# A change to a kernel

A Trainium2 kernel in raw Bass. Each change is traced through the code before it is run; then its result is given, and at the end why.

## The inputs

From the reference program:

~~~python
kernel_name = 'mk_seq_preln_d4_jaxref_r8_9cc96e'
~~~

The reference program's inputs, by name, type and shape:

~~~text
L0_attn_x: float32 [1, 1024, 256]
L0_attn_qn_g: float32 [256]
L0_attn_qn_b: float32 [256]
L0_attn_kvn_g: float32 [256]
L0_attn_kvn_b: float32 [256]
L0_attn_Wq: float32 [256, 256]
L0_attn_bq: float32 [256]
L0_attn_Wkv: float32 [256, 512]
L0_attn_bkv: float32 [512]
L0_attn_Wo: float32 [256, 256]
L0_attn_bo: float32 [256]
L0_attn_ln_g: float32 [16]
L0_attn_ln_b: float32 [16]
L0_ffn_W1: float32 [1024, 256]
L0_ffn_W2: float32 [256, 1024]
L0_ffn_W3: float32 [1024, 256]
L1_attn_WQ_w: float32 [256, 256]
L1_attn_WQ_b: float32 [256]
L1_attn_WK_w: float32 [256, 256]
L1_attn_WK_b: float32 [256]
L1_attn_WV_w: float32 [256, 256]
L1_attn_WV_b: float32 [256]
L1_attn_WO_w: float32 [256, 256]
L1_attn_WO_b: float32 [256]
L1_ffn_w_gate: float32 [256, 1024]
L1_ffn_w_up: float32 [256, 1024]
L1_ffn_w_down: float32 [1024, 256]
L2_attn_W: float32 [512, 256]
L2_attn_b: float32 [512]
L2_ffn_gate_w: float32 [256, 8]
L2_ffn_w_gate_up: float32 [8, 256, 1024]
L2_ffn_w_down: float32 [8, 512, 256]
L2_ffn_shared_gate_up: float32 [256, 1024]
L2_ffn_shared_down: float32 [512, 256]
L3_attn_wq: float32 [256, 256]
L3_attn_wk: float32 [256, 256]
L3_attn_wv: float32 [256, 256]
L3_attn_wo: float32 [256, 256]
L3_ffn_w_gate_up: float32 [2048, 256]
L3_ffn_w_proj: float32 [256, 1024]
~~~

## The kernel

This version passes the check below. Parts that the changes do not touch are left out, as marked.

~~~python
from contextlib import ExitStack
import numpy as np
import concourse.bass as bass
from concourse import mybir
P = 128
N = 1024
D = 256
T = N // P
KD = D // P
H = 1024
HEADS = 16
HD = D // HEADS
GROUPS = 4
GH = HEADS // GROUPS
NSLOT = 6
STK = NSLOT * HD
MP = 3
CH = 512
NC = N // CH
E = 8
# ... lines 21 to 26 left out
AX = mybir.AxisListType
class Chain:
    def __init__(self, eng, sem):
        self.eng, self.sem, self.n, self.base = eng, sem, 0, 0
    def step(self, ins):
        self.n += 1
        ins.then_inc(self.sem, 1)
        self.eng.wait_ge(self.sem, self.base + self.n)
class Mem:
    pass
SPLIT = ((0, 0), (0, 1), (1, 0))
EXACT = ((0, 0), (0, 1))
def products(n):
    steps = [(k, b, a) for k in range(KD) for b, a in (SPLIT if n == 2 else ((0, 0),))]
    return [step + (i == 0, i == len(steps) - 1) for i, step in enumerate(steps)]
def weight_parts(pool, raw, parts, ready, chain_sem):
    pool.wait_ge(*ready)
    pool.tensor_copy(parts[0][:], raw).then_inc(chain_sem, 1)
    pool.wait_ge(chain_sem, 1)
    pool.tensor_tensor(parts[1][:], raw, parts[0][:].bitcast(F32), ALU.subtract)
def sem(nc, own, name):
    own.append(nc.alloc_semaphore(name=name))
    return own[-1]
waiting_to_be_freed = []
def stage(work):
    def run(nc, ctx, *args, **kw):
        own = []
        work(nc, own, *args, **kw)
        for s in own:
            nc.gpsimd.sem_clear(s)
        for s in waiting_to_be_freed:
            nc.release_semaphore(s)
        waiting_to_be_freed[:] = own
# ... lines 60 to 66 stand in the diff
    tr_ready = sem(nc, ctx, tag + "_tr")
    evac_a = sem(nc, ctx, tag + "_evac_a")
    rounds = 2 if rotary_norm is not None else 1
# ... lines 70 to 76 stand in the diff
        std = sb("std", [P, T])
        warm = sb("warm", [P, 1])
        shift = sb("shift", [P, T // 2])
        length = sb("length", [P, T])
        ps = tmp.enter_context(nc.psum_tensor(tag + "ps", [P, 8, CH], F32))
        block = tmp.enter_context(nc.Block())
        PAIRS = T // 2
        BANKS = [(k, half) for half in range(2) for k in range(KD)]
        @block.vector
        def _(dve):
            count = 0
            def signal(ins):
                nonlocal count
                ins.then_inc(done, 1)
# ... lines 91 to 93 left out
            for r in range(rounds):
                a = m.x if r == 0 else xn
                for i in range(PAIRS + 3):
# ... lines 97 to 107 left out
                    if 2 <= i < PAIRS + 2:
                        q = i - 2
                        pair = slice(2 * q, 2 * q + 2)
# ... lines 111 to 179 left out
        def _(sp):
            for dst, src, s in loads:
                sp.dma_start(dst, src, allow_slow_non_contiguous=True).then_inc(s, 16)
        if side_work is not None:
            @block.gpsimd
            def _(pool):
                side_work(pool)
# ... lines 187 to 202 left out
def rotary_stage(nc, own, m, w, w_ready, xq, xk, bias, z):
    names = ("_mm", "_z", "_table", "_turn", "_centred", "_square", "_var", "_std", "_norm", "_vec", "_first")
    mm, z_s, table, turned, centred, squared, var_s, std_s, norm_s, vec, first = (sem(nc, own, "rot" + x) for x in names)
# ... lines 206 to 208 left out
    with ExitStack() as tmp:
        def sb(name, shape, dt=F32):
            return tmp.enter_context(nc.sbuf_tensor("rot" + name, shape, dt))
        raw = sb("raw", [P, T, NH2, HD])
        room = m.parts.bitcast(F32)
# ... lines 214 to 217 left out
        ps = tmp.enter_context(nc.psum_tensor("rotps", [P, T, CH], F32))
        block = tmp.enter_context(nc.Block())
# ... lines 220 to 225 left out
        def wide(a, c):
            return stat(a, c).unsqueeze(2).to_broadcast([P, CT * NH2, HD])
# ... lines 228 to 243 left out
            def take(c):
                dve.wait_ge(mm, (c + 1) * CT)
                i = ps[:, c * CT:c * CT + CT, :]
                dve.tensor_tensor(chunk(raw, c).rearrange("p t h d -> p t (h d)"), i,
                                  bias.unsqueeze(1).to_broadcast([P, CT, 2 * D]), ALU.add).then_inc(z_s, 1)
# ... lines 249 to 293 left out
        def _(pool):
            pool.wait_ge(table, 4)
            for c in range(1, CHUNKS):
                pool.wait_ge(z_s, c + 1)
                pool.tensor_tensor(pairs(cross, c, 0), pairs(raw, c, 1), table_of(sn, c, 0), ALU.mult).then_inc(turned, 1)
                pool.tensor_tensor(pairs(cross, c, 1), pairs(raw, c, 0), table_of(sn, c, 1), ALU.mult).then_inc(turned, 1)
                pool.tensor_tensor(chunk(z, c), chunk(raw, c), table_of(cc, c), ALU.mult).then_inc(turned, 1)
        @block.scalar
        def _(act):
            for i in range(CHUNKS + 1):
# ... lines 304 to 306 left out
                if i > 0:
                    act.wait_ge(var_s, i)
                    act.activation(stat(sd, i - 1), stat(var, i - 1), ACT.Sqrt, bias=m.eps5[:], scale=1.0 / HD)\
                       .then_inc(std_s, 1)
PARTS_OF = ((0, 0, 0, 1, 1, 2), (0, 1, 2, 0, 1, 0))
# ... lines 312 to 318 stand in the diff
    names = ("_full", "_whole", "_high", "_rest", "_mid", "_low", "_v_full")
    full, whole_s, high, rest_s, mid, low, v_full = (sem(nc, own, tag + x) for x in names)
    UNITS = [(f, w, c) for f in range(KD) for w in range(2) for c in range(NC)]
    with ExitStack() as tmp:
        parts = m.parts.rearrange("p (w f i n) -> p w f i n", w=2, f=KD, i=3)
        whole, rest = (tmp.enter_context(nc.sbuf_tensor(tag + n, [P, 2, CH], F32)) for n in ("whole", "rest"))
        ps = tmp.enter_context(nc.psum_tensor(tag + "ps", [P, len(UNITS), CH], F32))
        block = tmp.enter_context(nc.Block())
# ... lines 327 to 376 left out
        def _(pool):
            for u in range(len(UNITS)):
                pool.wait_ge(mid, u + 1)
                pool.tensor_tensor(part(u, 2), rest[:, u % 2, :], part(u, 1), ALU.subtract).then_inc(low, 1)
# ... lines 381 to 416 left out
def attention_stage(nc, ctx, m, tag, v_all, oT):
# ... lines 418 to 423 left out
    chain = sem(nc, ctx, tag + "_chain")
    NP = 8
    SB, TB = 3, 2
    with ExitStack() as tmp:
        def sb(name, shape, dt=F32):
            return tmp.enter_context(nc.sbuf_tensor(tag + name, shape, dt))
        def pb(name, shape, dt=F32):
# ... lines 431 to 433 left out
        mx = sb("mx", [P, T, 2])
# ... lines 435 to 441 left out
        block = tmp.enter_context(nc.Block())
# ... lines 443 to 557 left out
        def _(pool):
            for g in range(GROUPS):
                for kt in range(T):
                    if g > 0:
                        pool.wait_ge(pv_done, (g - 1) * NST + STEPS.index((NC - 1, kt)) + 1)
                    pool.tensor_copy(vg[:, kt, :, :], v_all[:, g, kt, :, :]).then_inc(v_ready, 1)
# ... lines 564 to 589 left out
        def _(sp):
            for n in range(2, 4):
                sp.wait_ge(m.written[n], 16)
            for g in range(1, GROUPS):
                sp.wait_ge(m.stacked, g * STACK_SIGNALS)
                for w in range(2):
                    read_stack(sp, m, g, w)
@stage
def out_stage(nc, ctx, m, tag, w, w_ready, bias, oT=None, att=None, turned=None):
    names = ("_tr1", "_norm", "_tr2", "_aT", "_mm", "_res", "_rz", "_had_mm", "_had_b", "_had_v", "_biased")
    tr1, norm, tr2, aT_s, mm, res, rzs, had_mm, had_b, had_v, biased = (sem(nc, ctx, tag + x) for x in names)
    with ExitStack() as tmp:
        def sb(name, shape, dt=F32):
            return tmp.enter_context(nc.sbuf_tensor(tag + name, shape, dt))
# ... lines 604 to 612 left out
        block = tmp.enter_context(nc.Block())
# ... lines 614 to 665 left out
        def _(dve):
            def normalise(t):
# ... lines 668 to 675 left out
            def add(t):
                dve.wait_ge(mm, t + 1)
                dve.tensor_tensor(m.x[:, t, :], ps3[:, t % 2, 0:D], m.x[:, t, :], ALU.add).then_inc(res, 1)
            if bias is not None:
                b = bias.unsqueeze(1).to_broadcast([P, T, D])
                dve.tensor_tensor(m.x[:], m.x[:], b, ALU.add).then_inc(biased, 1)
                dve.wait_ge(biased, 1)
            def butterflies(level):
# ... lines 684 to 690 left out
                dve.tensor_tensor(bv[:, :, 0, :], av[:, :, 0, :], av[:, :, 1, :], ALU.add).then_inc(had_v, 1)
                dve.tensor_tensor(bv[:, :, 1, :], av[:, :, 0, :], av[:, :, 1, :], ALU.subtract).then_inc(had_v, 1)
            for i in range(T + 2):
                if i < T and att is None:
                    normalise(i)
                if turned is not None and i in (2, 4, 6):
# ... lines 697 to 788 stand in the diff
    names = ("_gu", "_sg", "_h", "_hp", "_down", "_added", "_sq", "_acc", "_sum", "_rms", "_inv", "_hi", "_whi", "_wlo")
    gu, sgs, hs, hp, down, added, sqs, acc_s, sum_s, rms, inv, hi, whi, wlo = (sem(nc, ctx, tag + x) for x in names)
    U = NC * ft
    W = ft * P
    TC = CH // P
    OB = 1 if sums else 2
# ... lines 795 to 797 left out
    with ExitStack() as tmp:
        def sb(name, shape, dt=F32):
            return tmp.enter_context(nc.sbuf_tensor(tag + name, shape, dt))
        router = Router(nc, ctx, tmp, m, scale, tag + "router") if routed else None
        sg = sb("sg", [P, 2, CH])
# ... lines 803 to 809 left out
        ps_o = tmp.enter_context(nc.psum_tensor(tag + "ps_o", [P, OB, TC, D], F32))
        ps_q = tmp.enter_context(nc.psum_tensor(tag + "ps_q", [P, CH], F32)) if sums else None
        block = tmp.enter_context(nc.Block())
        def piece(a, f):
# ... lines 814 to 1000 left out
            def _(sp):
                loads(sp, wlo)
        if out is not None:
            @block.sync
            def _(sp):
                for c in range(NC):
                    sp.wait_ge(added, c + 1)
                    dst = out[0][c * CH:c * CH + CH, :].rearrange("(t p) d -> p t d", p=P)
                    sp.dma_start(dst, m.x[:, c * TC:(c + 1) * TC, :]).then_inc(out[1], 16)
                sp.wait_ge(out[1], 16 * NC)
        if side_work is not None:
            @block.gpsimd
            def _(pool):
                side_work(pool)
# ... lines 1015 to 1017 left out
    gu, sgs, hs, cast, keep, down, added, abss, cmps, cnt_s, whi, wlo, sel = (sem(nc, ctx, tag + x) for x in names)
    TC = CH // P
    NB = H // P // 4
    NU = NC * NB
    with ExitStack() as tmp:
        def sb(name, shape, dt=F32):
            return tmp.enter_context(nc.sbuf_tensor(tag + name, shape, dt))
        sg = sb("sg", [P, 2, CH])
# ... lines 1026 to 1032 left out
        ps_o = tmp.enter_context(nc.psum_tensor(tag + "ps_o", [P, 2, TC, D], F32))
        block = tmp.enter_context(nc.Block())
        PAIRS = {(0, 1): 0, (0, 2): 1, (1, 2): 3, (0, 3): 2, (1, 3): 4, (2, 3): 5}
# ... lines 1036 to 1177 left out
    mm, ga, sc, tr = (sem(nc, ctx, "rec_" + n) for n in ("mm", "ga", "sc", "tr"))
# ... lines 1179 to 1181 left out
        ps = tmp.enter_context(nc.psum_tensor("rec_ps", [P, 8, CH], F32))
        block = tmp.enter_context(nc.Block())
# ... lines 1184 to 1201 left out
        def _(act):
            for n, (f, c) in enumerate(ORDER):
                act.wait_ge(mm, n + 1)
                act.activation(gv[:, f, c * CH:c * CH + CH], ps[:, n, :], ACT.Sigmoid if f < 2 else ACT.Tanh,
                               bias=m.l2b[:, f:f + 1]).then_inc(ga, 1)
# ... lines 1207 to 1218 left out
def single_key_stage(nc, own, m, w, w_ready, att, blocks):
    names = ("mm", "ready", "chain", "ex", "used", "turned", "copied", "k_copied")
    mm, ready, chain, ex, used, turned, copied, k_copied = (sem(nc, own, "one_" + x) for x in names)
    RING = 3
    with ExitStack() as tmp:
        def sb(name, shape):
            return tmp.enter_context(nc.sbuf_tensor("one_" + name, shape, F32))
        s, mx, pr = (sb(n, [P, T, HEADS]) for n in ("s", "mx", "pr"))
        ps = tmp.enter_context(nc.psum_tensor("one_qkv", [P, RING, 2, CH], F32))
        ps_b = tmp.enter_context(nc.psum_tensor("one_blocks", [P, 2, N], BF16))
        block = tmp.enter_context(nc.Block())
# ... lines 1230 to 1269 left out
        def _(dve):
# ... lines 1271 to 1277 left out
            def weigh(t):
                dve.wait_ge(ex, t + 1)
                c.step(dve.tensor_reduce(s[:, t, :], pr[:, t, :].unsqueeze(2), AX.X, ALU.add))
                c.step(dve.reciprocal(s[:, t, :], s[:, t, :]))
                c.step(dve.tensor_tensor(pr[:, t, :], pr[:, t, :], s[:, t, :], ALU.mult))
                dve.tensor_tensor(heads(att[:, t, :]), heads(ps[:, t % RING, 1, 0:D]),
                                  pr[:, t, :].unsqueeze(2).to_broadcast([P, HEADS, HD]), ALU.mult).then_inc(used, 1)
# ... lines 1285 to 1289 left out
TERN = 2 * H * KD + D * H // P
TERN_STEPS = 8
PIECES = 6
class Ternary:
    G = 64
    def __init__(self, nc, stack, ctx, raw, w, ready):
        self.raw, self.w, self.ready = raw, w, ready
        self.size = TERN // PIECES
        self.done = ctx.enter_context(nc.semaphore("tern_done"))
# ... lines 1299 to 1313 stand in the diff
        if n == 0:
            dve.wait_ge(*self.ready)
            dve.tensor_copy(w, groups(self.raw)).then_inc(self.done, 1)
        elif n == 1:
            after(0)
            dve.tensor_reduce(self.total[:, :, 0], w, AX.X, ALU.add, apply_absolute_value=True).then_inc(self.done, 1)
        elif n == 2:
            after(0)
            dve.tensor_scalar(self.scale[:], self.total[:], 1.0 / G, 1e-8, ALU.mult, ALU.max).then_inc(self.done, 1)
            dve.scalar_tensor_tensor(out=self.a[:], in0=w, scalar=-1.0, in1=w, op0=ALU.mult, op1=ALU.max)
            after(1)
            dve.tensor_scalar(self.limit[:], self.scale[:], 257.0 / 512.0, None, ALU.mult).then_inc(self.done, 1)
        elif n == 3:
            after(1)
            dve.tensor_tensor(self.b[:], self.a[:], wide(self.limit), ALU.is_gt).then_inc(self.done, 1)
        elif n == 4:
            after(1)
            dve.tensor_tensor(self.a[:], self.b[:], wide(self.scale), ALU.mult).then_inc(self.done, 1)
        elif n == 5:
            after(1)
            dve.scalar_tensor_tensor(out=bits(self.b[:]), in0=bits(w), scalar=0x8000, in1=bits(self.a[:]),
                                     op0=ALU.bitwise_and, op1=ALU.bitwise_or).then_inc(self.done, 1)
        elif n == 6:
            after(1)
# ... lines 1338 to 1344 stand in the diff
        def sb(name, shape, dt=F32, stack=ctx):
            return stack.enter_context(nc.sbuf_tensor(name, shape, dt))
        m.x = sb("x", [P, T, D])
        m.ident = sb("ident", [P, P])
# ... lines 1349 to 1351 left out
        m.ones = sb("ones", [P, 1])
        m.eps5 = sb("eps5", [P, 1])
        m.ones_row = sb("ones_row", [MP, P], BF16)
        m.epsf = sb("epsf", [P, 1])
        index = sb("index", [P, E])
        m.index = index[:]
# ... lines 1358 to 1364 stand in the diff
        wide = lambda a: a.partition_broadcast(P)
        column = lambda a: a.rearrange("(k p) -> p k", p=P)
        I = H // 2
        def on(name, loads):
            return [(dst, src, s[name]) for dst, src in loads]
        def attn_weights(dst, ws):
            return [(dst[:, :, i * D:i * D + D], rows(ap[w])) for i, w in enumerate(ws)]
        def ffn_buffers(stack, tag, width, raw=True, parts=2):
            def pair(name, dt):
                return (sb(tag + name + "_gu", [P, KD, 2 * width], dt, stack), sb(tag + name + "_dn", [P, width // P, D], dt, stack))
            p = [pair("part%d" % i, F32R) for i in range(parts)]
            return pair("raw", F32) if raw else None, ([x[0] for x in p], [x[1] for x in p])
# ... lines 1377 to 1384 left out
        def x_parts(stack, tag):
            return [sb(tag + n, [P, KD, N], F32R, stack) for n in ("hi", "lo")]
        def stack_buffers(stack, layer):
            m.stacks = [sb(n + layer, [P, GROUPS, GH, N], BF16, stack=stack) for n in ("qs", "ks")]
            m.parts = sb("parts" + layer, [P, 2 * KD * 3 * N], BF16, stack=stack)[:]
            m.scratch = nc.dram_tensor("scratch" + layer, [2, 3, D, N], BF16, kind="Internal").ap()
            m.stacked = ctx.enter_context(nc.semaphore("stacked" + layer))
            m.stacked_ones = ctx.enter_context(nc.semaphore("stacked_ones" + layer))
            m.written = [ctx.enter_context(nc.semaphore("written%s_%d" % (layer, n))) for n in range(2 * KD)]
        def attention(stack, layer, v_all, wa, ready, bias, turned=None):
# ... lines 1395 to 1397 left out
        with ExitStack() as ffn0:
            raw0 = tuple(sb(n, sh, stack=ffn0) for n, sh in (("raw0_gu", [P, KD, 2 * H]), ("raw0_dn", [P, H // P, D])))
            with ExitStack() as l1w:
                wa1 = sb("wa1", [P, KD, 4 * D], stack=l1w)
                with ExitStack() as l0:
                    wa0 = sb("wa0", [P, KD, 4 * D], stack=l0)
# ... lines 1404 to 1427 left out
                        def _(sp):
                            for half, n in enumerate(("x", "x_rest")):
                                tiles = slice(half * T // 2, (half + 1) * T // 2)
                                sp.dma_start(m.x[:, tiles, :], ap["x"].rearrange("(t p) d -> p t d", p=P)[:, tiles, :])\
                                  .then_inc(s[n], 16)
                        @block.vector
                        def _(dve):
                            dve.memset(m.ones[:], 1.0)
                            dve.memset(m.ones_row[:], 1.0)
                            dve.memset(m.eps5[:], 1e-5)
                            dve.memset(m.epsf[:], float(np.finfo(np.float32).eps))
                            dve.wait_ge(s["x"], 16)
# ... lines 1440 to 1457 left out
                with ExitStack() as tmp:
# ... lines 1459 to 1461 left out
                    ffn_stage(nc, ctx, m, "f0", H // P, (raw0,), (parts,), lambda *_: (s["a"], 48),
                              side_work=lambda pool: weight_parts(pool, wa1[:, :, 0:3 * D], wp1, (s["wa1"], 64), made["wp1"]))
                l1 = l1w
# ... lines 1465 to 1468 left out
                loads = on("l1", [(l1b[:, i * D:i * D + D], wide(ap["L1_attn_W%s_b" % n])) for i, n in ((2, "V"), (3, "O"))]
                           + [(qk_bias[:, i, :], column(ap["L1_attn_W%s_b" % n])) for i, n in enumerate("QK")])
                loads += on("a1", ffn_loads(raw0, "L1G", "L1U", "L1D"))
                with ExitStack() as t2:
                    m.xp = x_parts(t2, "x2")
                    norm_stage(nc, ctx, m, "n2", parts=True, loads=loads,
                               side_work=lambda pool: pad_values(pool, v_all))
                    split_stage(nc, ctx, m, "s1", v_all, m.xp, wp1, l1b[:, 2 * D:3 * D], (s["l1"], 64), qk_bias)
                attention(l1, "1", v_all, wa1, (s["wa1"], 64), l1b[:, 3 * D:4 * D])
            with ExitStack() as tmp:
                _, parts = ffn_buffers(tmp, "f1", H, raw=False)
                m.xp = x_parts(tmp, "x3")
                norm_stage(nc, ctx, m, "n3", parts=True)
                sparse_ffn_stage(nc, ctx, m, "f1", raw0, parts, (s["a1"], 48))
# ... lines 1483 to 1532 stand in the diff
            for k in range(KD):
                for r in range(0, 2 * H // P, 8):
                    blocks.append(([tern[0][:, r + i, k * P:k * P + P] for i in range(8)],
                                   parts[0][0][:, k, r * P:(r + 8) * P].rearrange("p (r c) -> p r c", c=P)))
            for r in range(KD):
                blocks.append(([tern[1][:, r, i * P:i * P + P] for i in range(8)], parts[1][0][:, :, r * P:r * P + P]))
            with ExitStack() as tmp:
                wa3 = sb("wa3", [P, KD, 4 * D], stack=tmp)
# ... lines 1541 to 1549 left out
def host_arrays(inputs):
# ... lines 1551 to 1558 left out
    for to, of in (("W1T", "L0_ffn_W1"), ("W3T", "L0_ffn_W3"), ("W2T", "L0_ffn_W2"), ("WQT", "L1_attn_WQ_w"),
                   ("WKT", "L1_attn_WK_w"), ("WVT", "L1_attn_WV_w"), ("WOT", "L1_attn_WO_w"), ("L2WT", "L2_attn_W"),
                   ("L3QT", "L3_attn_wq"), ("L3KT", "L3_attn_wk"), ("L3VT", "L3_attn_wv"), ("L3OT", "L3_attn_wo")):
# ... lines 1562 to 1566 left out
    for n in ("ln_g", "ln_b"):
        a[n + "_rows"] = np.repeat(np.tile(i["L0_attn_" + n], P // HD)[:, None], 2 * KD, axis=1)
    a["c_ident"] = np.eye(P, dtype=np.float32)
    r = np.arange(P)
    a["c_above"] = np.where(r[:, None] > r[None, :], np.float32(NEG), np.float32(0))
    bits = np.array([[bin(p & q).count("1") & 1 for q in range(P)] for p in range(P)])
    a["c_had"] = (1 - 2 * bits).astype(np.float32)
    freqs = np.arange(0, HD, 2, dtype=np.float32) / np.float32(HD) * np.log(np.float32(30000.0))
    ang = (np.arange(N, dtype=np.float32)[:, None] * freqs[None, :].astype(np.float32)).astype(np.float64)
# ... lines 1576 to 1581 stand in the diff
    from concourse.bass_utils import run_bass_kernel_spmd
    arrays = host_arrays(inputs)
    waiting_to_be_freed.clear()
    nc = bacc.Bacc("TRN2", target_bir_lowering=False, num_devices=1)
    ap = {n: nc.dram_tensor("in_" + n, list(a.shape), mybir.dt.from_np(a.dtype), kind="ExternalInput").ap()
# ... lines 1587 to 1591 left out
~~~

## The check

Each version is built for the chip and then run in the instruction-level simulator with its race detector on. The run must end, and the outputs must be finite and agree with the reference within bounds. A version can fail by a data race, a semaphore race, a deadlock, NaN or inf, wrong values, a read of memory that it has not written, or a refusal by the build. The simulator fills memory that was never written with NaN and refuses most reads of bytes that still belong to an earlier tile.

## Change 1, to the kernel above

~~~diff
--- before.py
+++ after.py
@@ -60,7 +60,7 @@
     return run
 @stage
 def norm_stage(nc, ctx, m, tag, rotary_norm=None, parts=False, side_work=None, loads=(), ident_ready=None,
-               scales_ready=None, second_half=None):
+               scales_ready=None, second_half=None, keep=None):
     done, stats, std_ready = (sem(nc, ctx, tag + x) for x in ("_done", "_stats", "_std"))
     shift_ready = sem(nc, ctx, tag + "_shift")
     xn_v, xn_a = sem(nc, ctx, tag + "_xn_v"), sem(nc, ctx, tag + "_xn_a")
@@ -70,7 +70,7 @@
     with ExitStack() as tmp:
         def sb(name, shape, dt=F32):
             return tmp.enter_context(nc.sbuf_tensor(tag + name, shape, dt))
-        xn = sb("xn", [P, T, D])
+        xn = sb("xn", [P, T, D]) if keep is None else keep
         st = sb("st", [P, T, 6])
         mv = sb("mv", [P, T, 2])
         rstd = sb("rstd", [P, T])
@@ -312,7 +312,7 @@
 def read_stack(sp, m, g, w):
     for slot, part in enumerate(PARTS_OF[w]):
         src = m.scratch[w, part, g * GH * HD:(g + 1) * GH * HD, :].rearrange("(h d) n -> d h n", d=HD)
-        sp.dma_start(m.stacks[w][slot * HD:(slot + 1) * HD, g, :, :], src).then_inc(m.stacked, 16)
+        sp.dma_start(m.stacks[w][slot:STK:NSLOT, g, :, :], src).then_inc(m.stacked, 16)
 STACK_SIGNALS = 2 * NSLOT * 16
 @stage
 def split_stage(nc, own, m, tag, v_all, xs, ws, v_bias, w_ready, bias, scale=None, z=None):
@@ -697,92 +697,305 @@
                     butterflies(i // 2 - 1)
                 if i >= 2:
                     add(i - 2)
-class Router:
-    def __init__(self, nc, own, stack, m, comb, tag):
+BS = 128
+NB = 23
+@stage
+def moe_stage(nc, own, m, tag, sh, raws, tern, sh_ready, raws_ready, xs, ys, zeroed):
+    names = ("_logits", "_rows", "_turned", "_ex", "_route", "_picked", "_ranks", "_slots", "_placed", "_ids",
+             "_gu", "_sg", "_h", "_used", "_added", "_xt", "_xe", "_ht", "_he", "_y", "_ye", "_sums")
+    (logits, rows_s, turned, ex, route, picked, ranks, slots, placed, ids,
+     gu, sgs, hs, used, added, xt, xe, ht, he, yd, ye, sums) = (sem(nc, own, tag + x) for x in names)
+    I = H // 2
+    FT = I // P
+    TC = CH // P
+    UNITS = [("shared", 0, f) for f in range(FT)] + [("block", b, 0) for b in range(NB)] + \
+            [("shared", 1, f) for f in range(FT)]
+    B0 = FT
+    B1 = FT + NB
+    XS, YS = 4, 3
+    PAIRS = T // 2
+    got = [sem(nc, own, tag + "_got%d" % i) for i in range(XS)]
+    outs = [sem(nc, own, tag + "_out%d" % i) for i in range(YS)]
+    back = [sem(nc, own, tag + "_back%d" % i) for i in range(PAIRS)]
+    gu_raw, dn_raw = raws
+    with ExitStack() as tmp:
         def sb(name, shape, dt=F32):
-            return stack.enter_context(nc.sbuf_tensor(tag + name, shape, dt))
-        self.m, self.comb = m, comb
-        self.mm, self.copied, self.ex, self.chain = (sem(nc, own, tag + n) for n in ("mm", "copied", "ex", "chain"))
-        self.lg, self.eq, self.o1, self.o2 = (sb(n, [P, T, E]) for n in ("lg", "eq", "o1", "o2"))
-        self.mx, self.sm, self.m1, self.m2, self.ix = (sb(n, [P, T, 1]) for n in ("mx", "sm", "m1", "m2", "ix"))
-        self.gp = [sb("g%d" % n, [P, KD, E], F32R) for n in range(2)]
-    def step(self, n):
-        if n == 0:
-            self.logits()
-        elif n == 1:
-            self.probabilities()
-        elif n == 2:
-            self.find(self.m1)
-        elif n == 3:
-            self.take(self.o1)
-        elif n == 4:
-            self.find(self.m2)
-        elif n == 5:
-            self.take(self.o2)
-        elif n == 6:
-            self.weigh()
-        elif n == 7:
-            self.normalise()
-    def split(self, dve):
-        self.c = Chain(dve, self.chain)
-        self.dve = dve
-        dve.memset(self.comb[:, :, 0:1], 1.0)
-        self.c.step(dve.tensor_copy(self.gp[0][:], self.m.gate_w[:]))
-        self.c.step(dve.tensor_tensor(self.gp[1][:], self.m.gate_w[:], self.gp[0][:].bitcast(F32), ALU.subtract))
-    def product(self, pe, rows, ps):
-        self.rows, self.ps = rows, ps
-        pe.wait_ge(self.chain, 2)
-        for c in range(NC):
-            for k, b, a, start, stop in products(2):
-                ins = pe.matmul(rows[0:E, c * CH:c * CH + CH], self.gp[b][:, k, :], self.m.xp[a][:, k, c * CH:c * CH + CH],
-                                start=start, stop=stop)
-        ins.then_inc(self.mm, 1)
-    def copy(self, act, room):
-        act.wait_ge(self.mm, 1)
-        act.activation(room[0:E, :], self.rows[0:E, :], ACT.Copy).then_inc(self.copied, 1)
-    def turn(self, pe, room):
-        pe.wait_ge(self.copied, 1)
-        for t in range(T):
-            ins = pe.transpose(self.ps[:, t, :], room[0:E, t * P:t * P + P], self.m.ident[0:E, 0:E])
-        ins.then_inc(self.mm, 1)
-    def exponentials(self, act):
-        act.wait_ge(self.ex, 1)
-        act.activation(self.lg[:], self.lg[:], ACT.Exp).then_inc(self.ex, 1)
-    def wide(self, a):
-        return a[:].to_broadcast([P, T, E])
-    def index(self):
-        return self.m.index.unsqueeze(1).to_broadcast([P, T, E])
-    def logits(self):
-        dve = self.dve
-        dve.wait_ge(self.mm, 2)
-        self.c.step(dve.tensor_reduce(self.mx[:, :, 0], self.ps, AX.X, ALU.max))
-        dve.tensor_tensor(self.lg[:], self.ps, self.wide(self.mx), ALU.subtract).then_inc(self.ex, 1)
-    def probabilities(self):
-        dve, c = self.dve, self.c
-        dve.wait_ge(self.ex, 2)
-        c.step(dve.tensor_reduce(self.sm[:, :, 0], self.lg[:], AX.X, ALU.add))
-        c.step(dve.reciprocal(self.sm[:], self.sm[:]))
-        c.step(dve.tensor_tensor(self.lg[:], self.lg[:], self.wide(self.sm), ALU.mult))
-    def find(self, top):
-        dve, c = self.dve, self.c
-        c.step(dve.tensor_reduce(top[:, :, 0], self.lg[:], AX.X, ALU.max))
-        c.step(dve.tensor_tensor(self.eq[:], self.lg[:], self.wide(top), ALU.is_ge))
-        c.step(dve.tensor_tensor(self.eq[:], self.eq[:], self.index(), ALU.mult))
-    def take(self, one):
-        dve, c = self.dve, self.c
-        c.step(dve.tensor_reduce(self.ix[:, :, 0], self.eq[:], AX.X, ALU.min))
-        c.step(dve.tensor_tensor(one[:], self.index(), self.wide(self.ix), ALU.is_equal))
-        c.step(dve.scalar_tensor_tensor(out=self.lg[:], in0=one[:], scalar=-2.0, in1=self.lg[:], op0=ALU.mult, op1=ALU.add))
-    def weigh(self):
-        dve, c = self.dve, self.c
-        c.step(dve.tensor_tensor(self.o1[:], self.o1[:], self.wide(self.m1), ALU.mult))
-        c.step(dve.tensor_tensor(self.o2[:], self.o2[:], self.wide(self.m2), ALU.mult))
-        c.step(dve.tensor_tensor(self.o1[:], self.o1[:], self.o2[:], ALU.add))
-    def normalise(self):
-        dve, c = self.dve, self.c
-        c.step(dve.tensor_tensor(self.m1[:], self.m1[:], self.m2[:], ALU.add))
-        c.step(dve.reciprocal(self.m1[:], self.m1[:]))
-        c.step(dve.tensor_tensor(self.comb[:, :, 1:1 + E], self.o1[:], self.wide(self.m1), ALU.mult))
+            return tmp.enter_context(nc.sbuf_tensor(tag + name, shape, dt))
+        sg = sb("sg", [P, 2, CH])
+        h = sb("h", [P, 2, CH])
+        hT = sb("hT", [P, 2, FT, BS])
+        x_in = sb("x_in", [P, XS, D])
+        xT_b = sb("xT_b", [P, 2, KD, BS])
+        y = sb("y", [P, YS, D])
+        y_back = gu_raw[:, 0:2].rearrange("p e k n -> p (e k n)").rearrange("p (i t d) -> p i t d", i=2, t=T)
+        rows = sb("rows", [E, N])
+        lg, eq, sel32 = (sb(n, [P, T, E]) for n in ("lg", "eq", "sel32"))
+        one = sb("one", [P, 2, T, E])
+        where = sb("where", [P, 2, T, E])
+        sel = sb("sel", [P, T, E], BF16)
+        top = sb("top", [P, 2, T, 1])
+        mx, sm, ix = (sb(n, [P, T, 1]) for n in ("mx", "sm", "ix"))
+        over = sb("over", [P, E, T])
+        blocks_of, ends, starts = (sb(n, [P, E]) for n in ("blocks_of", "ends", "starts"))
+        past = sb("past", [P, NB, E])
+        ids_f = sb("ids_f", [P, NB])
+        ids_i = sb("ids_i", [P, NB], mybir.dt.int32)
+        slot_f = sb("slot_f", [P, 2, T])
+        slot_i = sb("slot_i", [P, 2, T], mybir.dt.int32)
+        ps = tmp.enter_context(nc.psum_tensor(tag + "ps", [P, 8, CH], F32))
+        ps_o = ps[:, 4:6, :].rearrange("p b (t d) -> p (b t) d", d=D)
+        ps_rows = ps[:, 6:8, :].rearrange("p b n -> p (b n)")
+        ps_turned = ps[:, 6, 0:T * E].rearrange("p (t e) -> p t e", e=E)
+        ps_rank = ps[:, 7, 0:T * E].rearrange("p (t e) -> p t e", e=E)
+        ps_count = ps[:, 6, T * E:T * E + E]
+        block = tmp.enter_context(nc.Block())
+        index = m.index.unsqueeze(1).to_broadcast([P, T, E])
+        @block.tensor
+        def _(pe):
+            def router_products():
+                pe.wait_ge(*m.gate_ready)
+                for c in range(NC):
+                    for k in range(KD):
+                        ins = pe.matmul(ps_rows[0:E, c * CH:c * CH + CH], m.gate_w[:, k, :],
+                                        m.xT[:, k, c * CH:c * CH + CH], start=(k == 0), stop=(k == KD - 1))
+                ins.then_inc(logits, 1)
+            def router_turn():
+                pe.wait_ge(rows_s, 1)
+                for t in range(T):
+                    ins = pe.transpose(ps_turned[:, t, :], rows[:, t * P:t * P + P], m.ident[0:E, 0:E])
+                ins.then_inc(turned, 1)
+            def count():
+                pe.wait_ge(picked, 1)
+                for t in range(T):
+                    ins = pe.matmul(ps_count, m.all_ones[:], sel[:, t, :], start=(t == 0), stop=(t == T - 1))
+                pe.matmul(ps_rank, m.before[:], sel[:], start=True, stop=False, skip_group_check=True)
+                for t in range(T - 1):
+                    later = sel[:, t, :].unsqueeze(1).to_broadcast([P, T - 1 - t, E])
+                    ins = pe.matmul(ps_rank[:, t + 1:T, :], m.all_ones[:], later, start=False, stop=(t == T - 2),
+                                    skip_group_check=True)
+                ins.then_inc(ranks, 1)
+            def gate_up(u):
+                kind, a, f = UNITS[u]
+                if kind == "block":
+                    pe.wait_ge(xe, a + 1)
+                    if a == 0:
+                        pe.wait_ge(*raws_ready)
+                if u >= 2:
+                    pe.wait_ge(hs, u - 1)
+                for s in range(2):
+                    for k in range(KD):
+                        o = ps[:, 2 * s + u % 2, :]
+                        if kind == "shared":
+                            ins = pe.matmul(o, sh[0][:, k, s * I + f * P:s * I + f * P + P], m.xT[:, k, a * CH:a * CH + CH],
+                                            start=(k == 0), stop=(k == KD - 1))
+                        else:
+                            w = gu_raw[:, bass.ds(expert[a], 1), k, s * I:s * I + I].rearrange("p a n -> p (a n)")
+                            ins = pe.matmul(o, xT_b[:, a % 2, k, :], w, start=(k == 0), stop=(k == KD - 1))
+                ins.then_inc(gu, 1)
+            def turn_x(b):
+                pe.wait_ge(got[b % XS], 16 * (b // XS + 1))
+                if b >= 1:
+                    pe.wait_ge(xe, b)
+                for k in range(KD):
+                    ins = pe.transpose(ps[:, 7, k * BS:k * BS + BS], x_in[:, b % XS, k * P:k * P + P], m.ident[:])
+                ins.then_inc(xt, 1)
+            def turn_h(u):
+                b = UNITS[u][1]
+                pe.wait_ge(hs, u + 1)
+                if b < 2:
+                    pe.wait_ge(added, 1)
+                else:
+                    pe.wait_ge(he, b - 1)
+                for f in range(FT):
+                    ins = pe.transpose(ps[:, 4 + b % 2, f * BS:f * BS + BS], h[:, u % 2, f * P:f * P + P], m.ident[:])
+                ins.then_inc(used, 1)
+                ht_of[b] = u + 1
+            def down(b):
+                pe.wait_ge(he, b + 1)
+                if b >= 1:
+                    pe.wait_ge(ye, b)
+                for f in range(FT):
+                    w = dn_raw[:, bass.ds(expert[b], 1), f, :].rearrange("p a n -> p (a n)")
+                    ins = pe.matmul(ps[:, 6, 0:D], hT[:, b % 2, f, :], w, start=(f == 0), stop=(f == FT - 1))
+                ins.then_inc(yd, 1)
+            def shared_down(u):
+                _, c, f = UNITS[u]
+                pe.wait_ge(hs, u + 1)
+                if c == 1 and f == 0:
+                    pe.wait_ge(he, NB)
+                for t in range(TC):
+                    ins = pe.matmul(ps_o[:, t, :], h[:, u % 2, t * P:t * P + P], sh[1][:, f, :],
+                                    start=(f == 0 and t % 2 == 0), stop=(f == FT - 1 and t % 2 == 1),
+                                    skip_group_check=True)
+                ins.then_inc(used, 1)
+            ht_of = {}
+            expert = {}
+            router_products()
+            pe.wait_ge(*sh_ready)
+            for u, (kind, a, f) in enumerate(UNITS):
+                if u == B0:
+                    pe.wait_ge(ids, 1)
+                    for b in range(NB):
+                        expert[b] = pe.value_load(ids_i[0:1, b:b + 1], min_val=0, max_val=E - 1)
+                    turn_x(0)
+                gate_up(u)
+                if u == 0:
+                    router_turn()
+                if u == 2:
+                    count()
+                if B0 <= u < B1 - 1:
+                    turn_x(a + 1)
+                if u > 0:
+                    if UNITS[u - 1][0] == "shared":
+                        shared_down(u - 1)
+                    else:
+                        turn_h(u - 1)
+                if B0 + 2 <= u < B1 + 2:
+                    down(u - 2 - B0)
+            shared_down(len(UNITS) - 1)
+        @block.scalar
+        def _(act):
+            act.wait_ge(logits, 1)
+            act.activation(rows[:], ps_rows[0:E, :], ACT.Copy).then_inc(rows_s, 1)
+            for u, (kind, a, f) in enumerate(UNITS):
+                if u == B0:
+                    act.wait_ge(xt, 1)
+                    act.activation(xT_b[:, 0], ps[:, 7, 0:KD * BS].rearrange("p (k n) -> p k n", k=KD), ACT.Copy)\
+                       .then_inc(xe, 1)
+                act.wait_ge(gu, u + 1)
+                if u >= 2:
+                    act.wait_ge(hs, u - 1)
+                act.activation(sg[:, u % 2, :], ps[:, u % 2, :], ACT.Silu).then_inc(sgs, 1)
+                if u == 0:
+                    act.wait_ge(ex, 1)
+                    act.activation(lg[:], lg[:], ACT.Exp).then_inc(ex, 1)
+                if B0 <= u < B1 - 1:
+                    b = a + 1
+                    act.wait_ge(xt, b + 1)
+                    act.activation(xT_b[:, b % 2], ps[:, 7, 0:KD * BS].rearrange("p (k n) -> p k n", k=KD), ACT.Copy)\
+                       .then_inc(xe, 1)
+                if B0 + 1 <= u < B1 + 1:
+                    b = u - 1 - B0
+                    act.wait_ge(used, u)
+                    if b >= 2:
+                        act.wait_ge(yd, b - 1)
+                    act.activation(hT[:, b % 2].rearrange("p f n -> p (f n)"), ps[:, 4 + b % 2, :], ACT.Copy).then_inc(he, 1)
+        @block.vector
+        def _(dve):
+            c = Chain(dve, route)
+            def wide(a):
+                return a[:].to_broadcast([P, T, E])
+            def probabilities():
+                dve.wait_ge(turned, 1)
+                c.step(dve.tensor_reduce(mx[:, :, 0], ps_turned, AX.X, ALU.max))
+                dve.tensor_tensor(lg[:], ps_turned, wide(mx), ALU.subtract).then_inc(ex, 1)
+            def choose(i):
+                peak, mask = top[:, i], one[:, i]
+                c.step(dve.tensor_reduce(peak[:, :, 0], lg[:], AX.X, ALU.max))
+                c.step(dve.tensor_tensor(eq[:], lg[:], peak.to_broadcast([P, T, E]), ALU.is_ge))
+                c.step(dve.tensor_tensor(eq[:], eq[:], index, ALU.mult))
+                c.step(dve.tensor_reduce(ix[:, :, 0], eq[:], AX.X, ALU.min))
+                c.step(dve.tensor_tensor(mask, index, wide(ix), ALU.is_equal))
+                if i == 0:
+                    c.step(dve.scalar_tensor_tensor(out=lg[:], in0=mask, scalar=-2.0, in1=lg[:], op0=ALU.mult, op1=ALU.add))
+            def choices():
+                dve.wait_ge(ex, 2)
+                c.step(dve.tensor_reduce(sm[:, :, 0], lg[:], AX.X, ALU.add))
+                c.step(dve.reciprocal(sm[:], sm[:]))
+                c.step(dve.tensor_tensor(lg[:], lg[:], wide(sm), ALU.mult))
+                choose(0)
+                choose(1)
+                dve.tensor_tensor(sel[:], one[:, 0], one[:, 1], ALU.add).then_inc(picked, 1)
+            def weights():
+                c.step(dve.tensor_tensor(sm[:], top[:, 0], top[:, 1], ALU.add))
+                c.step(dve.reciprocal(sm[:], sm[:]))
+                c.step(dve.tensor_tensor(top[:], top[:], sm[:].unsqueeze(1).to_broadcast([P, 2, T, 1]), ALU.mult))
+            def places():
+                dve.wait_ge(ranks, 1)
+                c.step(dve.tensor_tensor(over[:], ps_count.unsqueeze(2).to_broadcast([P, E, T]),
+                                         m.steps[:, 0:T].unsqueeze(1).to_broadcast([P, E, T]), ALU.is_gt))
+                c.step(dve.tensor_reduce(blocks_of[:], over[:], AX.X, ALU.add))
+                c.step(dve.tensor_tensor_scan(ends[:], m.steps[:, T:T + E], blocks_of[:], 0.0, ALU.mult, ALU.add))
+                c.step(dve.tensor_tensor(starts[:], ends[:], blocks_of[:], ALU.subtract))
+                c.step(dve.scalar_tensor_tensor(out=sel32[:], in0=starts[:].unsqueeze(1).to_broadcast([P, T, E]),
+                                                scalar=float(BS), in1=ps_rank, op0=ALU.mult, op1=ALU.add))
+                c.step(dve.tensor_tensor(where[:], one[:], sel32[:].unsqueeze(1).to_broadcast([P, 2, T, E]), ALU.mult))
+                c.step(dve.tensor_reduce(slot_f[:], where[:], AX.X, ALU.add))
+                dve.tensor_copy(slot_i[:], slot_f[:]).then_inc(slots, 1)
+                c.step(dve.tensor_tensor(past[:], m.steps[:, T + E:T + E + NB].unsqueeze(2).to_broadcast([P, NB, E]),
+                                         ends[:].unsqueeze(1).to_broadcast([P, NB, E]), ALU.is_ge))
+                c.step(dve.tensor_reduce(ids_f[:], past[:], AX.X, ALU.add))
+                dve.tensor_scalar(ids_i[:], ids_f[:], float(E - 1), None, ALU.min).then_inc(ids, 1)
+            def add_shared(half):
+                dve.wait_ge(used, FT if half == 0 else len(UNITS))
+                for t in range(TC):
+                    i = half * TC + t
+                    ins = dve.tensor_tensor(m.x[:, i, :], ps_o[:, t, :], m.x[:, i, :], ALU.add)
+                ins.then_inc(added, 1)
+            def y_out(b):
+                dve.wait_ge(yd, b + 1)
+                if b >= YS:
+                    dve.wait_ge(outs[b % YS], 16 * (b // YS))
+                dve.tensor_copy(y[:, b % YS, :], ps[:, 6, 0:D]).then_inc(ye, 1)
+            steps = 0
+            probabilities()
+            for u, (kind, a, f) in enumerate(UNITS):
+                dve.wait_ge(sgs, u + 1)
+                if u >= 2:
+                    dve.wait_ge(used, u - 1)
+                dve.tensor_tensor(h[:, u % 2, :], sg[:, u % 2, :], ps[:, 2 + u % 2, :], ALU.mult).then_inc(hs, 1)
+                if u == 0:
+                    choices()
+                if u == 2:
+                    places()
+                    weights()
+                if u == B0:
+                    add_shared(0)
+                if B0 + 2 <= u < B1 + 2:
+                    y_out(u - 2 - B0)
+                for _ in range(3 if B0 < u else 0):
+                    if steps < PIECES * TERN_STEPS:
+                        tern.step(dve, steps // TERN_STEPS, steps % TERN_STEPS)
+                        steps += 1
+            add_shared(1)
+            dve.wait_ge(added, 2)
+            for q in range(PAIRS):
+                dve.wait_ge(back[q], 16 * 4)
+                for i in range(2):
+                    for t in (2 * q, 2 * q + 1):
+                        if i == 1:
+                            dve.wait_ge(sums, t + 1)
+                        ins = dve.scalar_tensor_tensor(out=m.x[:, t, :], in0=y_back[:, i, t, :], scalar=top[:, i, t, :],
+                                                       in1=m.x[:, t, :], op0=ALU.mult, op1=ALU.add)
+                        if i == 0:
+                            ins.then_inc(sums, 1)
+        @block.sync
+        def _(sp):
+            for b in range(NB + 3):
+                if b == 0:
+                    sp.wait_ge(placed, 16 * 2 * T)
+                if b < NB:
+                    if b >= XS:
+                        sp.wait_ge(xt, b - XS + 1)
+                    sp.dma_start(x_in[:, b % XS, :], xs[b * BS:b * BS + BS, :]).then_inc(got[b % XS], 16)
+                if b >= 3:
+                    sp.wait_ge(ye, b - 2)
+                    sp.dma_start(ys[(b - 3) * BS:(b - 2) * BS, :], y[:, (b - 3) % YS, :]).then_inc(outs[(b - 3) % YS], 16)
+        @block.gpsimd
+        def _(pool):
+            pool.wait_ge(*zeroed)
+            pool.wait_ge(slots, 1)
+            for t in range(T):
+                for i in range(2):
+                    pool.indirect_dma_start(xs[:, :], bass.IndirectOffsetOnAxis(ap=slot_i[:, i, t:t + 1], axis=0),
+                                            m.xn[:, t, :], None).then_inc(placed, 16)
+            for i in range(YS):
+                pool.wait_ge(outs[i], 16 * ((NB - i + YS - 1) // YS))
+            for t in range(T):
+                for i in range(2):
+                    pool.indirect_dma_start(y_back[:, i, t, :], None, ys[:, :],
+                                            bass.IndirectOffsetOnAxis(ap=slot_i[:, i, t:t + 1], axis=0))\
+                        .then_inc(back[t // 2], 16)
 @stage
 def ffn_stage(nc, ctx, m, tag, ft, raw, parts, ready, sets=1, scale=None, sums=False, loads=None, side_work=None, routed=False,
               out=None, ternary=None):
@@ -1299,15 +1512,15 @@
         NG = self.size // self.G
         def sb(name, shape, dt):
             return stack.enter_context(nc.sbuf_tensor(name, shape, dt))
-        self.v, self.a, self.b = (sb(n, [P, NG, self.G], BF16) for n in ("tern_v", "tern_a", "tern_b"))
+        self.a, self.b = (sb(n, [P, NG, self.G], BF16) for n in ("tern_a", "tern_b"))
         self.total, self.limit = (sb(n, [P, NG, 1], F32) for n in ("tern_total", "tern_limit"))
         self.scale = sb("tern_scale", [P, NG, 1], BF16)
     def step(self, dve, piece, n):
         NG, G = self.size // self.G, self.G
-        groups = lambda t: t[:, bass.ds(piece * self.size, self.size)].rearrange("p (g e) -> p g e", e=G)
+        groups = lambda t: t[:, piece * self.size:(piece + 1) * self.size].rearrange("p (g e) -> p g e", e=G)
         wide = lambda v: v[:].to_broadcast([P, NG, G])
         bits = lambda t: t.bitcast(mybir.dt.uint16)
-        w = self.v[:]
+        w = groups(self.w)
         before = piece * (TERN_STEPS + 1) + n
         def after(count):
             dve.wait_ge(self.done, before + count)
@@ -1338,7 +1551,7 @@
             dve.tensor_tensor(self.a[:], self.b[:], w, ALU.subtract).then_inc(self.done, 1)
         elif n == 7:
             after(1)
-            dve.tensor_tensor(groups(self.w), w, self.a[:], ALU.add).then_inc(self.done, 1)
+            dve.tensor_tensor(w, w, self.a[:], ALU.add).then_inc(self.done, 1)
 def build(nc, ap, out):
     with ExitStack() as ctx:
         m = Mem()
@@ -1358,7 +1571,7 @@
         m.gate_w = sb("gate_w", [P, KD, E])
         m.l2b = sb("l2b", [P, 4])
         s = {n: ctx.enter_context(nc.semaphore("load_" + n)) for n in
-             ("x", "x_rest", "consts", "l0", "wa0", "a", "l1", "wa1", "a1", "wa2", "b", "pair", "odd", "wa3", "raw", "out")}
+             ("x", "x_rest", "consts", "l0", "wa0", "a", "l1", "wa1", "a1", "wa2", "b", "zeroed", "experts", "wa3", "raw", "out")}
         made = {n: ctx.enter_context(nc.semaphore("made_" + n)) for n in ("wp1", "wp2")}
         m.consts_ready = (s["consts"], 16 * 5)
         rows = lambda a: a.rearrange("(k p) n -> p k n", p=P)
@@ -1483,50 +1696,49 @@
         tern_all = sb("tern", [P, TERN], BF16)
         tern = [tern_all[:, 0:2 * H * KD].rearrange("p (r d) -> p r d", d=D),
                 tern_all[:, 2 * H * KD:].rearrange("p (k h) -> p k h", h=H)]
+        xs, ys = (nc.dram_tensor(n, [NB * BS, D], F32, kind="Internal").ap() for n in ("slots_in", "slots_out"))
         with ExitStack() as moe:
-            rings = [ffn_buffers(moe, "e%d" % i, I) for i in range(2)]
-            raws, parts = [r[0] for r in rings], [r[1] for r in rings]
-            t_raw = sb("traw", [P, TERN], stack=moe)
-            gup, dnp = ap["L2_ffn_w_gate_up"], ap["L2_ffn_w_down"]
+            gu_raw = sb("gu_raw", [P, E, KD, 2 * I], stack=moe)
+            dn_raw = sb("dn_raw", [P, E, I // P, D], stack=moe)
+            shared = (sb("shared_gu", [P, KD, 2 * I], stack=moe), sb("shared_dn", [P, I // P, D], stack=moe))
+            zero = sb("zero", [P, D], stack=moe)
+            m.steps = sb("steps", [P, T + E + NB], stack=moe)
+            before32 = sb("before32", [P, P], stack=moe)
+            m.before, m.all_ones = (sb(n, [P, P], BF16, moe) for n in ("before", "all_ones"))
+            gue = ap["L2_ffn_w_gate_up"].rearrange("e (k p) n -> p e k n", p=P)
+            dne = ap["L2_ffn_w_down"].rearrange("e (k p) n -> p e k n", p=P)
+            m.gate_ready = (s["wa2"], 16 * 5)
             with ExitStack() as rec:
                 wa2 = sb("wa2", [P, KD, 2 * D], stack=rec)
                 loads = on("wa2", [(wa2[:], rows(ap["L2WT"])), (m.l2b[:], column(ap["L2_attn_b"])),
-                                   (m.gate_w[:], rows(ap["L2_ffn_gate_w"]))])
-                loads += on("b", [(raws[0][0][:], rows(ap["L2_ffn_shared_gate_up"])),
-                                  (raws[0][1][:], rows(ap["L2_ffn_shared_down"]))])
-                loads += on("odd", [(raws[1][0][:], rows(gup[0])), (raws[1][1][:], rows(dnp[0]))])
-                loads += on("raw", [(t_raw[:, 0:2 * H * KD].rearrange("p (r d) -> p r d", d=D), rows(ap["L3_ffn_w_gate_up"])),
-                                    (t_raw[:, 2 * H * KD:].rearrange("p (k h) -> p k h", h=H), rows(ap["L3_ffn_w_proj"]))])
+                                   (m.gate_w[:], rows(ap["L2_ffn_gate_w"])), (before32[:], ap["c_before"]),
+                                   (m.steps[:], wide(ap["c_steps"]))])
+                loads += on("b", [(shared[0][:], rows(ap["L2_ffn_shared_gate_up"])),
+                                  (shared[1][:], rows(ap["L2_ffn_shared_down"]))])
+                loads += on("zeroed", [(xs.rearrange("(b p) d -> p b d", p=P), zero[:].unsqueeze(1).to_broadcast([P, NB, D]))])
+                for e in range(E):
+                    loads += on("experts", [(gu_raw[:, e], gue[:, e]), (dn_raw[:, e], dne[:, e])])
                 m.xp = x_parts(rec, "x4")
                 wp2 = weight_buffers(rec, "wp2", 2 * D)
-                norm_stage(nc, ctx, m, "n4", parts=True, loads=loads,
-                           side_work=lambda pool: weight_parts(pool, wa2[:], wp2, (s["wa2"], 48), made["wp2"]))
+                def prepare(pool):
+                    weight_parts(pool, wa2[:], wp2, (s["wa2"], 16 * 5), made["wp2"])
+                    pool.tensor_copy(m.before[:], before32[:])
+                    pool.memset(m.all_ones[:], 1.0)
+                with nc.Block() as block:
+                    @block.vector
+                    def _(dve):
+                        dve.memset(zero[:], 0.0)
+                norm_stage(nc, ctx, m, "n4", parts=True, loads=loads, side_work=prepare)
                 recurrence_stage(nc, ctx, m, wp2)
-            comb = sb("comb", [P, T, 1 + E], stack=moe)
-            m.xp = x_parts(moe, "x5")
-            norm_stage(nc, ctx, m, "n5", parts=True)
+            m.xT = sb("xT5", [P, KD, N], stack=moe)
+            m.xn = sb("xn5", [P, T, D], stack=moe)
+            t_raw = sb("traw", [P, TERN], stack=moe)
+            norm_stage(nc, ctx, m, "n5", keep=m.xn, loads=on("raw", [
+                (t_raw[:, 0:2 * H * KD].rearrange("p (r d) -> p r d", d=D), rows(ap["L3_ffn_w_gate_up"])),
+                (t_raw[:, 2 * H * KD:].rearrange("p (k h) -> p k h", h=H), rows(ap["L3_ffn_w_proj"]))]))
             ternary = Ternary(nc, moe, ctx, t_raw, tern_all, (s["raw"], 32))
-            gue = gup.rearrange("e (k p) n -> p e k n", p=P)
-            dne = dnp.rearrange("e (k p) n -> p e k n", p=P)
-            def expert_loads(sp, wlo):
-                def load(p):
-                    sp.wait_ge(wlo, p * (I // P) + I // P)
-                def start(buf, e, n):
-                    sp.dma_start(raws[buf][0][:], gue[:, e, :, :]).then_inc(s[n], 16)
-                    sp.dma_start(raws[buf][1][:], dne[:, e, :, :]).then_inc(s[n], 16)
-                load(0)
-                start(0, 1, "pair")
-                with sp.Fori(0, (E - 2) // 2) as i:
-                    load(i * 2 + 1)
-                    start(1, i * 2 + 2, "odd")
-                    load(i * 2 + 2)
-                    start(0, i * 2 + 3, "pair")
-            def ready(p, buf, is_first):
-                if is_first:
-                    return s["b"], 32
-                return (s["pair"], p * 16) if buf == 0 else (s["odd"], p * 16 + 16)
-            ffn_stage(nc, ctx, m, "f2", I // P, raws, parts, ready, sets=1 + E, scale=comb, loads=expert_loads,
-                      ternary=ternary, routed=True)
+            moe_stage(nc, ctx, m, "f2", shared, (gu_raw, dn_raw), ternary, (s["b"], 32), (s["experts"], 16 * 2 * E),
+                      xs, ys, (s["zeroed"], 16))
         with ExitStack() as last:
             _, parts = ffn_buffers(last, "f3", H, raw=False, parts=1)
             blocks = []
@@ -1576,6 +1788,8 @@
     co, si = np.cos(ang), np.sin(ang)
     a["c_cossin"] = np.concatenate([co, co, -si, si], axis=1).astype(np.float32)
     a["c_index"] = np.arange(-E, 0).astype(np.float32)
+    a["c_before"] = (r[:, None] < r[None, :]).astype(np.float32)
+    a["c_steps"] = np.concatenate([np.arange(0, N, BS), np.ones(E), np.arange(NB)]).astype(np.float32)
     return {k: np.ascontiguousarray(v) for k, v in a.items()}
 def kernel(**inputs):
     import concourse.bacc as bacc
~~~

### Trace

1. The diff, hunk by hunk.
   - `norm_stage` gains `keep`, which replaces its own `xn` buffer.
   - `read_stack` writes partitions `slot:STK:NSLOT` instead of a block of 16.
   - `Router` goes. `moe_stage` arrives with 22+4+3+4 = 33 semaphores, all eight PSUM banks, DRAM `xs` and `ys`, and `y_back` laid over `gu_raw`.
   - `Ternary` drops `v` and works in place in `self.w` with static slices.
   - Semaphores "pair" and "odd" become "zeroed" and "experts".
   - `build` keeps all experts resident, adds `zero`, `steps`, `before`, `all_ones`, `xT5` and `xn5`, and moves the `t_raw` load into n5.
   - The host adds `c_before` and `c_steps`.

2. `read_stack`. `slot:96:6` gives 16 partitions, matching d = 0..15. Slots 0..5 cover 0..95 once. Does the permutation alter scores? Both `w` use the same row formula, so q and k rows still pair, and the contraction is a sum over rows. The step sits in dim 0, where the Trainium skill says the DGE takes the partition.

3. Capacity. There are 2048 assignments over eight experts, and the sum of ceil(n/128) is at most floor((2048+8*127)/128) = 23 = `NB`. `c_steps` has 8+8+23 = 39 entries, the width of `m.steps`. `count > 0,128,..,896` summed is ceil(count/128). The scan multiplies by ones and adds, so it is a running sum. `past` counts ends at or below b, clamped to 7, within the `value_load` bounds.

4. Ranks. `before[p,q]` is p<q, so `lhsT.T @ sel` counts earlier tokens in a tile, and the all-ones products add earlier tiles. The bf16 inputs are 0 or 1 and sums are fp32, so they are exact. The first rank matmul has `start=True` over all 64 columns of bank 7, and the rest accumulate. `ps_count` clears bits in bank 6 beside `ps_turned`, but `pe.wait_ge(picked, 1)` comes after the last read of that.

5. Do the start-up waits close a cycle? PE: `logits`, `gate_up(0)`, `router_turn` (needs `rows_s`, Scalar's first act). Vector subtracts and raises `ex` to 1; Scalar does unit 0's Silu, then Exp, giving `ex` 2; `choices` raises `picked`. PE reaches `count` after `gate_up(2)`. `places` follows unit 2's product and raises `slots` and `ids`. PE waits for `ids` at u=4. No step waits on a later one.

6. Scatter. `pool.wait_ge(*zeroed)` and `slots` precede 16 indirect DMAs; 16*16 = 256 = `16 * 2 * T`. Slots are unique, so no row repeats. Padding rows keep the zeros, hence no NaN. Blocks 0..22 write every row of `ys`. `zero` is filled in its own Block before the n4 loads.

7. Block pipeline, u=4. Scalar waits `xt` 1 and copies `xT_b[0]`; PE does `gate_up(4)`, then `turn_x(1)` after `xe` 1, then `shared_down(3)`, making `used` 4. Vector's `add_shared(0)` waits `used` 4 and raises `added`. At u=5 `turn_h(4)` waits `hs` 5 and `added` 1, so banks 4 and 5 are free. At u=6 `down(0)` needs `he` 1, which Scalar gives at u=5 after `used` 5.

8. Is SP's order a trap? At b=3 it loads x3, then waits `ye` 1; only then x4. PE needs x4 in `turn_x(4)` at u=7, while `down(0)` comes at u=6 and Vector's `y_out(0)` at u=6. In general x_b needs block b-4's y, produced one PE iteration before `turn_x(b)`. The order holds.

9. Reuse distances. Writing `xT_b[b%2]` follows `gu` of block b-1, so block b-2 has been read. Writing `hT[b%2]` waits `yd` b-1, so `down(b-2)` is done. `down(b)` waits `ye` b before rewriting bank 6. `turn_x(b)` waits `xe` b before bank 7. `h` waits `used` u-1, and `sg` waits `hs` u-1. Gate/up banks 0..3 wait `hs` u-1. Each PSUM bank has its handover, including bank 6 between PE and Vector.

10. The tail. At u=27 `turn_h(26)` is issued, and Scalar raises `he` to 23 that trip. `shared_down(27)` at u=28 waits `he` 23 before clearing bank 4, and `down(22)` follows. `used` reaches 31 = `len(UNITS)` for `add_shared(1)`. `ps_o` uses `start` on even t only, and odd t finds cleared bits and overwrites.

11. Does the gather land on weights still read? `outs` waits are 8, 8 and 7 DMAs, exactly 23 blocks. Each follows `ye`, hence `yd`, hence every expert matmul on PE. `y_back` holds 2*8*256 = 4096 words, the first two experts' 4096. `back` receives four DMAs per pair, and 64 is waited.

12. DMA semaphores shared by slots. `got` and `outs` get a next increment only after the previous DMA was waited on (`xt`, or `y_out`'s wait), so no early count is possible. "experts" totals 16 DMAs = 256, "wa2" five, "raw" two; each is waited at the full total.

13. `Ternary`. A piece makes nine increments, and `before` is still piece*9+n. Step 0 writes a fresh slice, steps 1 and 2 wait, and step 7's in-place add follows `after(1)`. There are 26 units*3 = 78 calls against 48 needed.

14. Space in bytes per partition: experts 98304, shared 12288, zero/steps/before/ones 2204, `xT5` and `xn5` 16384, `traw` 24576, `tern` 12288, Ternary about 4256, `x` and small constants about 9100, moe buffers 25600+3480. The sum is about 208.5 thousand of about 212,800. About 4.3 KB is left for unprinted persistent constants; those lines are left out, so this stays a risk.

15. Operand legality. GpSimd touches only SBUF and DRAM here; each Vector op has at most one PSUM input; fp32 meets fp32 and bf16 meets bf16; outputs fill at most one bank. PE holds 23 loaded expert registers; the Trainium skill does not give a register limit. The write of `m.xT` in n5 is in left-out lines.

16. Weighing. No ordering or arithmetic fault appears. The riskiest new access is the gather over `gu_raw`, closed by `pool.wait_ge(outs[i], ...)`. Space and PE registers are the remaining doubts, neither shown to fail. A pass is expected.

Verdict before the run: it passes the check (chance of passing: 69 in 100).

### Result

The version passed the check. It also gave the right result on a Trainium2 chip.

## Why change 1 passed

A near version failed with a semaphore race:

~~~text
SemaphoreRace: PE (I-10077) waits for semaphore $157 f2_got >= 16, which can be met by SP (I-12329) (incremented it to 16) and also by SP (I-12332) (incremented it to 64): on hardware the wait may pass after either.
~~~

From that version to this one:

~~~diff
--- before.py
+++ after.py
@@ -702,8 +702,8 @@
 @stage
 def moe_stage(nc, own, m, tag, sh, raws, tern, sh_ready, raws_ready, xs, ys, zeroed):
-    names = ("_logits", "_rows", "_turned", "_ex", "_route", "_picked", "_ranks", "_slots", "_placed", "_ids", "_got",
-             "_gu", "_sg", "_h", "_used", "_added", "_xt", "_xe", "_ht", "_he", "_y", "_ye", "_out", "_back", "_sums")
-    (logits, rows_s, turned, ex, route, picked, ranks, slots, placed, ids, got,
-     gu, sgs, hs, used, added, xt, xe, ht, he, yd, ye, outs, back, sums) = (sem(nc, own, tag + x) for x in names)
+    names = ("_logits", "_rows", "_turned", "_ex", "_route", "_picked", "_ranks", "_slots", "_placed", "_ids",
+             "_gu", "_sg", "_h", "_used", "_added", "_xt", "_xe", "_ht", "_he", "_y", "_ye", "_sums")
+    (logits, rows_s, turned, ex, route, picked, ranks, slots, placed, ids,
+     gu, sgs, hs, used, added, xt, xe, ht, he, yd, ye, sums) = (sem(nc, own, tag + x) for x in names)
     I = H // 2
     FT = I // P
@@ -714,4 +714,8 @@
     B1 = FT + NB
     XS, YS = 4, 3
+    PAIRS = T // 2
+    got = [sem(nc, own, tag + "_got%d" % i) for i in range(XS)]
+    outs = [sem(nc, own, tag + "_out%d" % i) for i in range(YS)]
+    back = [sem(nc, own, tag + "_back%d" % i) for i in range(PAIRS)]
     gu_raw, dn_raw = raws
     with ExitStack() as tmp:
@@ -790,5 +794,5 @@
                 ins.then_inc(gu, 1)
             def turn_x(b):
-                pe.wait_ge(got, 16 * (b + 1))
+                pe.wait_ge(got[b % XS], 16 * (b // XS + 1))
                 if b >= 1:
                     pe.wait_ge(xe, b)
@@ -932,5 +936,5 @@
                 dve.wait_ge(yd, b + 1)
                 if b >= YS:
-                    dve.wait_ge(outs, 16 * (b - YS + 1))
+                    dve.wait_ge(outs[b % YS], 16 * (b // YS))
                 dve.tensor_copy(y[:, b % YS, :], ps[:, 6, 0:D]).then_inc(ye, 1)
             steps = 0
@@ -956,13 +960,14 @@
             add_shared(1)
             dve.wait_ge(added, 2)
-            for i in range(2):
-                for t in range(T):
-                    dve.wait_ge(back, 16 * (i * T + t + 1))
-                    if i == 1:
-                        dve.wait_ge(sums, t + 1)
-                    ins = dve.scalar_tensor_tensor(out=m.x[:, t, :], in0=y_back[:, i, t, :], scalar=top[:, i, t, :],
-                                                   in1=m.x[:, t, :], op0=ALU.mult, op1=ALU.add)
-                    if i == 0:
-                        ins.then_inc(sums, 1)
+            for q in range(PAIRS):
+                dve.wait_ge(back[q], 16 * 4)
+                for i in range(2):
+                    for t in (2 * q, 2 * q + 1):
+                        if i == 1:
+                            dve.wait_ge(sums, t + 1)
+                        ins = dve.scalar_tensor_tensor(out=m.x[:, t, :], in0=y_back[:, i, t, :], scalar=top[:, i, t, :],
+                                                       in1=m.x[:, t, :], op0=ALU.mult, op1=ALU.add)
+                        if i == 0:
+                            ins.then_inc(sums, 1)
         @block.sync
         def _(sp):
@@ -973,8 +978,8 @@
                     if b >= XS:
                         sp.wait_ge(xt, b - XS + 1)
-                    sp.dma_start(x_in[:, b % XS, :], xs[b * BS:b * BS + BS, :]).then_inc(got, 16)
+                    sp.dma_start(x_in[:, b % XS, :], xs[b * BS:b * BS + BS, :]).then_inc(got[b % XS], 16)
                 if b >= 3:
                     sp.wait_ge(ye, b - 2)
-                    sp.dma_start(ys[(b - 3) * BS:(b - 2) * BS, :], y[:, (b - 3) % YS, :]).then_inc(outs, 16)
+                    sp.dma_start(ys[(b - 3) * BS:(b - 2) * BS, :], y[:, (b - 3) % YS, :]).then_inc(outs[(b - 3) % YS], 16)
         @block.gpsimd
         def _(pool):
@@ -985,9 +990,11 @@
                     pool.indirect_dma_start(xs[:, :], bass.IndirectOffsetOnAxis(ap=slot_i[:, i, t:t + 1], axis=0),
                                             m.xn[:, t, :], None).then_inc(placed, 16)
-            pool.wait_ge(outs, 16 * NB)
-            for i in range(2):
-                for t in range(T):
+            for i in range(YS):
+                pool.wait_ge(outs[i], 16 * ((NB - i + YS - 1) // YS))
+            for t in range(T):
+                for i in range(2):
                     pool.indirect_dma_start(y_back[:, i, t, :], None, ys[:, :],
-                                            bass.IndirectOffsetOnAxis(ap=slot_i[:, i, t:t + 1], axis=0)).then_inc(back, 16)
+                                            bass.IndirectOffsetOnAxis(ap=slot_i[:, i, t:t + 1], axis=0))\
+                        .then_inc(back[t // 2], 16)
 @stage
 def ffn_stage(nc, ctx, m, tag, ft, raw, parts, ready, sets=1, scale=None, sums=False, loads=None, side_work=None, routed=False,
~~~

The riskiest place is the block pipeline's DMA signalling. SP starts the loads of x0, x1 and x2 with no wait between them, and x3 before the first `ye` wait, so several loads are in flight together.

The line that keeps this right is `got = [sem(nc, own, tag + "_got%d" % i) for i in range(XS)]`, with `pe.wait_ge(got[b % XS], 16 * (b // XS + 1))`. One slot's semaphore takes its next 16 only after `sp.wait_ge(xt, b - XS + 1)`, which follows PE's wait for the previous load of that slot.

The near version put every load on one `got`, and `turn_x(0)` waited for 16. The message says that wait "can be met by SP (I-12329) (incremented it to 16) and also by SP (I-12332) (incremented it to 64)": likely the first and the fourth load, four times 16 being 64.

The Trainium skill's DMA page gives the rule: a DMA's increments come from engines that finish independently, so two DMAs in flight on one semaphore can fill a count before the first has landed; it asks for one semaphore per in-flight slot.

`outs` is split by `YS` in the same way. `back` is split by pair, and each wait takes the full total of four gathers, 64.

The trace in hindsight. The forecast was right. Step 12 decided it: each `got` or `outs` semaphore gets its next increment only after the previous DMA on it was waited on. Step 11 has `back` waited at its total, and its counts 8, 8 and 7 hold.

Step 9's "Writing `hT[b%2]` waits `yd` b-1, so `down(b-2)` is done" holds when recounted: `yd` b-1 means downs 0 to b-2.

Step 14's sum leaves out unprinted constants, and step 15 left open the `m.xT` write and PE's 23 expert registers; the passing build and run settle these doubts for this version. The chip run also gave the right result.

To carry over. When loads or stores run through a ring of slots, check that DMAs in flight together do not share a semaphore awaited at intermediate counts: give each slot its own, and find the wait that orders its next increment after the last one, or after the wait that consumed it.
